# A change to a kernel

A Trainium2 kernel in raw Bass. Each change is traced through the code before it is run; then its result is given, and at the end why.

## The inputs

From the reference program:

~~~python
kernel_name = 'mk_cond_resid_d1_seqx_r2_8d1098'
_drawn_inputs = setup_inputs
def setup_inputs(seed: int=0):
    np.random.seed(seed)
    _w = jnp.asarray
    def _rec_inputs():
        import jax
        import jax.numpy as jnp
        _rk = jax.random.key(seed)
        x = -0.0003929 + 0.9999 * jax.random.normal(jax.random.fold_in(_rk, 1), (64, 128, 2048), jnp.float32)
        _lenS = 128 - jax.random.randint(jax.random.fold_in(_rk, 7), (64,), 0, max(1, 128 // 4) + 1, jnp.int32)
        _lenS2 = 128 - jax.random.randint(jax.random.fold_in(_rk, 8), (64,), 0, max(1, 128 // 4) + 1, jnp.int32)
        itok_B_8_3872 = jax.random.randint(jax.random.fold_in(_rk, 11), (64,), 8, 3873, jnp.int32)
        return (x, itok_B_8_3872)
    x, itok_B_8_3872 = _rec_inputs()
    def _L0_cond_setup():
        import math
        import jax, jax.numpy as jnp
        import numpy as np
        H, N, B, L = (128, 64, 16, 2048)
        DT_MIN, DT_MAX = (0.001, 0.1)
        def _get_kernel(log_dt, C, log_A_real, A_imag, length):
            Cc = C[..., 0] + 1j * C[..., 1]
            dt = jnp.exp(log_dt)
            A = -jnp.exp(log_A_real) + 1j * A_imag
            dtA = A * dt[:, None]
            P = dtA[:, :, None] * jnp.arange(length, dtype=jnp.float32)
            Cs = Cc * (jnp.exp(dtA) - 1.0) / A
            K = 2.0 * jnp.einsum('hn,hnl->hl', Cs, jnp.exp(P)).real
            return K
        key = jax.random.key(seed)
        ks = jax.random.split(key, 6)
        u = jax.random.normal(ks[0], (B, H, L), dtype=jnp.float32)
        length = jax.random.randint(ks[1], (B,), 0, L)
        log_dt = jax.random.uniform(ks[2], (H,), dtype=jnp.float32) * (math.log(DT_MAX) - math.log(DT_MIN)) + math.log(DT_MIN)
        C = jax.random.normal(ks[3], (H, N, 2), dtype=jnp.float32)
        log_A_real = jnp.log(0.5 * jnp.ones((H, N), dtype=jnp.float32))
        A_imag = math.pi * jnp.broadcast_to(jnp.arange(N, dtype=jnp.float32), (H, N))
        D = jax.random.normal(ks[4], (H,), dtype=jnp.float32)
        return {'u': u, 'length': length, 'log_dt': log_dt, 'C': C, 'log_A_real': log_A_real, 'A_imag': A_imag, 'D': D}
    _L0_cond_all = _L0_cond_setup()
    _L0_cond_in = {k: v for k, v in _L0_cond_all.items() if k in ('log_dt', 'C', 'log_A_real', 'A_imag', 'D')}
    del _L0_cond_all
    return {'x': x, 'itok_B_8_3872': itok_B_8_3872, 'L0_cond_log_dt': _L0_cond_in['log_dt'], 'L0_cond_C': _L0_cond_in['C'], 'L0_cond_log_A_real': _L0_cond_in['log_A_real'], 'L0_cond_A_imag': _L0_cond_in['A_imag'], 'L0_cond_D': _L0_cond_in['D']}
def setup_inputs(seed=0):
    import zlib
    import numpy as np
    out = dict(_drawn_inputs(seed))
    spreads = {'L0_cond_log_A_real': (-0.6931471824645996, 0.2)}
    factors = {}
    for name, (base, spread) in spreads.items():
        noise = np.random.default_rng([zlib.crc32(name.encode()), seed]).standard_normal(out[name].shape)
        drawn = base * np.exp(spread * noise) if base else spread * noise
        out[name] = jnp.asarray(drawn.astype(out[name].dtype))
    for name, factor in factors.items():
        out[name] = (out[name] * factor).astype(out[name].dtype)
    return out
~~~

## The kernel

This version passes the check below. Parts that the changes do not touch are left out, as marked.

~~~python
import math
from contextlib import ExitStack
import concourse.bass as bass
from concourse import mybir
ALU = mybir.AluOpType
ACT = mybir.ActivationFunctionType
F32 = mybir.dt.float32
F32R = mybir.dt.float32r
I32 = mybir.dt.int32
B, H, L, N = 64, 128, 2048, 64
P = 128
BLK = 128
CHUNK = 2 * BLK
HALF = L // 2
CPH = HALF // CHUNK
NC = 2 * CPH
SQ = 16
SLOTS = 6
GROUPS = H // SLOTS
KROW = 384
PAD = BLK - 1
POWERS = [2 ** k for k in range(11)]
# ... lines 23 to 37 stand in the diff
T_END = len(STEPS)
WARM_TABLES, WARM_LOOP, WARM_SCAN = 32, 18, 10
BY_VECTOR = [20, 21, 23, 26, 29, 31, 33]
def s4d_kernel(nc, x, length, log_dt, C, log_A_real, A_imag, D, out):
    ctx = ExitStack()
    with ctx:
        def sb(name, shape, dt=F32):
            return ctx.enter_context(nc.sbuf_tensor(name, shape, dt))
        def sem(name):
            return ctx.enter_context(nc.semaphore(name))
        krows = nc.dram_tensor("krows", [H, KROW], F32)
        prm = sb("prm", [P, 1 + N])
        cin = sb("cin", [P, 2 * N])
        aim = sb("aim", [P, N])
        dall = sb("dall", [P, H])
        dsel = sb("dsel", [P, 1])
        ilen = sb("ilen", [P, 1], I32)
        flen = sb("flen", [P, 1])
        ex0 = sb("ex0", [P, 1 + N])
        wide = sb("wide", [P, 3 * NPOW * N])
        em1 = sb("em1", [P, N])
# ... lines 59 to 68 stand in the diff
        B2 = sb("B2", [P, H, SQ])
        q1 = sb("q1", [P, NPOW * N])
# ... lines 71 to 91 stand in the diff
        flo = [sb(f"flo{i}", [P, CHUNK], F32R) for i in range(2)]
        traw = [sb(f"traw{i}", [P, CHUNK]) for i in range(2)]
        thi = [sb(f"thi{i}", [P, CHUNK], F32R) for i in range(2)]
        tlo = [sb(f"tlo{i}", [P, CHUNK], F32R) for i in range(2)]
        npn = NPOW * N
        def view(t, a=0):
            return t[:, a:a + npn].rearrange("p (k n) -> p k n", n=N)
        arg = view(q4)
        lre = view(lre_flat[:])
        NB = room[:].rearrange("p s t -> p (s t)").rearrange("p (i c n) -> p i c n", i=SQ, n=N)
        NX = xall[:, 3:SLOTS, :].rearrange("p s t -> p (s t)").rearrange("p (i c n) -> p i c n", i=SQ, n=N)
        w2_flat = W2[:].rearrange("p a h i -> p (a h i)")
        mag, sn, sh = (view(w2_flat, q * npn) for q in range(3))
        ang, lim = view(wide), view(wide, npn)
# ... lines 106 to 108 left out
        xt = [bank("xt_even"), bank("xt_odd")]
        vb = [bank(f"v{i}") for i in range(2)]
        yb = [[bank(f"y{i}{k}") for k in range(2)] for i in range(2)]
        pro = [vb[0], vb[1], yb[0][0], yb[0][1], yb[1][0], yb[1][1]]
        l1r, norm, g_re, g_im, t1, t2, t3 = (small[:, i, :] for i in range(7))
        ar, ai = ex0[:, 1:1 + N], aim[:]
# ... lines 115 to 126 left out
        s_g = sem("s_g")
        s_nb = sem("s_nb")
        s_ny = sem("s_ny")
        s_nx = sem("s_nx")
        s_nxp = sem("s_nxp")
# ... lines 132 to 141 stand in the diff
        s_kz = sem("s_kz")
        s_kd = sem("s_kd")
        s_x = [sem(f"s_x{i}") for i in range(SLOTS)]
        s_out = [sem(f"s_out{i}") for i in range(SLOTS)]
        s_t = [sem(f"s_t{i}") for i in range(2)]
# ... lines 147 to 169 stand in the diff
            for j in range(SLOTS):
                body(0, j)
            with eng.Fori(1, GROUPS - 1) as g:
                for j in range(SLOTS):
                    body(g, j)
            for h in range((GROUPS - 1) * SLOTS, H):
                body(h // SLOTS, h % SLOTS)
        def e_bank(j):
            return yb[(j + 1) % 2][1][:, 0:2 * P]
        def on(g, j, d):
# ... lines 180 to 185 stand in the diff
            return slice(SQ // 2, SQ) if n == 0 else slice(0, SQ // 2)
        def level(eng, link, table, re, im, first, temps, k, lo=0, hi=N):
            m = 2 ** k
            old, new = slice(SQ - m, SQ), slice(SQ - 2 * m, SQ - m)
            c, s = (t[:, first + k, lo:hi].unsqueeze(1).broadcast_to([P, m, hi - lo]) for t in (lre, lim))
            rc, is_, rs, ic = (t[:, 0:(hi - lo) * m].rearrange("p (m n) -> p m n", m=m) for t in temps)
            eng.tensor_tensor(rc, table[:, old, re, lo:hi], c, ALU.mult)
            eng.tensor_tensor(is_, table[:, old, im, lo:hi], s, ALU.mult)
            eng.tensor_tensor(rs, table[:, old, re, lo:hi], s, ALU.mult)
            link(eng.tensor_tensor(ic, table[:, old, im, lo:hi], c, ALU.mult))
            eng.tensor_tensor(table[:, new, re, lo:hi], rc, is_, ALU.subtract)
            return eng.tensor_tensor(table[:, new, im, lo:hi], rs, ic, ALU.add)
        def minus(eng, table, n):
            return eng.tensor_scalar(table[:, half(n), 2, :], table[:, half(n), 0, :], -1.0, None, ALU.mult)
        def filled(eng, t):
            eng.wait_ge(s_fill[t % BANKS], t // BANKS + 1)
        def four(t):
            return pro[t % BANKS][:].rearrange("p (i h) -> p i h", h=H)
        def place(t):
# ... lines 205 to 207 left out
            whole = {"Y1": W1[:, 1], "Y2": W2[:, 1], "X1": W1[:, 0], "X2": W2[:, 0], "B1": B1[:], "B2": B2[:],
                     "bsel": bsel[:], "R": RV[:]}[table]
# ... lines 210 to 212 left out
        def _(sp):
            sp.dma_start(prm[:, 0:1], log_dt.rearrange("(h a) -> h a", a=1)).then_inc(s_prm, 16)
            sp.dma_start(prm[:, 1:1 + N], log_A_real).then_inc(s_prm, 16)
            sp.dma_start(cin[:], C.rearrange("h n c -> h (n c)")).then_inc(s_ca, 16)
            sp.dma_start(aim[:], A_imag).then_inc(s_ca, 16)
            sp.dma_start(dall[:], D.rearrange("(a h) -> a h", a=1).broadcast_to([P, H])).then_inc(s_len, 16)
            for f in range(2):
                sp.dma_start(ilen[f * B:(f + 1) * B, :], length.rearrange("(b a) -> b a", a=1)).then_inc(s_len, 16)
            def load_x(g, j):
                for f in range(2):
                    sp.dma_start(xs[j][f * B:(f + 1) * B, :].rearrange("p (m t) -> p m t", t=CHUNK),
                                 x_v[chan(g, j), f]).then_inc(s_x[j], 16)
# ... lines 225 to 229 left out
            def load_t(g, j):
                src = bass.AP(krows.ap().tensor, chan(g, j) * KROW, [[1, P], [1, CHUNK]])
                sp.dma_start(traw[j % 2][:], src).then_inc(s_t[j % 2], 16)
# ... lines 233 to 237 left out
            for c in range(8):
                dst = bass.AP(krows.ap().tensor, c * KROW, [[SQ, SQ], [8 * KROW, SQ], [1, SQ]])
                sp.dma_start(dst, ksb[c * SQ:(c + 1) * SQ, :, c * SQ:(c + 1) * SQ]).then_inc(s_kd, 16)
# ... lines 241 to 244 left out
            def slot(g, j):
                h = chan(g, j)
                if exists(g, j, 3):
                    if exists(g, j, -3):
                        sp.wait_ge(s_out[(j + 3) % SLOTS], 32 * on(g, j, 3)[0])
                    load_x(*on(g, j, 3))
                if exists(g, j, 2):
                    sp.wait_ge(s_intra, h + 1)
                    load_t(*on(g, j, 2))
                if exists(g, j, -1):
                    sp.wait_ge(s_pred, 2 * h)
                    store(*on(g, j, -1))
            filled(sp, T_END - 1)
            groups(sp, slot)
            last = ((H - 1) // SLOTS, (H - 1) % SLOTS)
            for part in range(2):
                sp.wait_ge(s_pred, 2 * H - 1 + part)
                store(*last, slice(part * CPH // 2, (part + 1) * CPH // 2))
            for j in range(SLOTS):
                sp.wait_ge(s_out[j], 32 * len(range(j, H, SLOTS)) + (32 if j == last[1] else 0))
        @block.gpsimd
        def _(pool):
            done = [0]
            def link(ins):
                done[0] += 1
                ins.then_inc(s_gp, 1)
                pool.wait_ge(s_gp, done[0])
            link(pool.memset(zpad[:], 0.0))
# ... lines 273 to 279 stand in the diff
            pool.wait_ge(s_ex0, 1)
            pool.wait_ge(s_ca, 16 * 2)
            c_re = cin[:].rearrange("p (n c) -> p c n", c=2)[:, 0, :]
            c_im = cin[:].rearrange("p (n c) -> p c n", c=2)[:, 1, :]
            pool.tensor_tensor(t1, ar, ar, ALU.mult)
            link(pool.tensor_tensor(t2, ai, ai, ALU.mult))
            pool.tensor_tensor(norm, t1, t2, ALU.add).then_inc(s_norm, 1)
            link(pool.tensor_tensor(t3, c_im, ai, ALU.mult))
            link(pool.tensor_tensor(g_re, c_re, ar, ALU.mult))
            link(pool.tensor_tensor(g_re, t3, g_re, ALU.subtract))
            link(pool.tensor_tensor(t3, c_im, ar, ALU.mult))
            link(pool.tensor_tensor(g_im, c_re, ai, ALU.mult))
            link(pool.tensor_tensor(g_im, g_im, t3, ALU.add))
            pool.wait_ge(s_norm, 2)
            pool.tensor_tensor(g_re, g_re, norm, ALU.mult).then_inc(s_g, 1)
            pool.tensor_tensor(g_im, g_im, norm, ALU.mult).then_inc(s_g, 1)
# ... lines 296 to 299 left out
            temps = [room_x[:, q * SQ // 2 * N:(q + 1) * SQ // 2 * N] for q in range(4)]
            link(level(pool, link, NB, 1, 2, 0, temps, 0))
            link(level(pool, link, NB, 1, 2, 0, temps, 1))
            level(pool, link, NB, 1, 2, 0, temps, 2).then_inc(s_nb, 1)
            pool.wait_ge(s_nb, 1)
            level(pool, link, NB, 1, 2, 0, temps, 3).then_inc(s_nb, 1)
            pool.wait_ge(s_nx, 1)
            part = SQ // 2 * (N - XSPLIT)
            temps = [wide[:, a:a + part] for a in (0, part, 2 * npn, 2 * npn + part)]
# ... lines 309 to 319 stand in the diff
                b2 = B2[:, h].unsqueeze(1).unsqueeze(1).broadcast_to([P, 2, SQ, SQ])
                if exists(g, j, -1):
# ... lines 322 to 350 stand in the diff
            act.activation(sh.rearrange("p k n -> p (k n)"), flat, ACT.Sin, scale=0.5).then_inc(s_sin, 1)
            act.wait_ge(s_lam, 1)
            copy(NX[:, SQ - 1, 0, :], lre[:, 0, :])
            copy(NX[:, SQ - 1, 1, :], lim[:, 0, :]).then_inc(s_xini, 1)
            def outer(n):
                act.wait_ge(s_nb, n + 1)
                copy(NB[:, half(n), 0, :], NB[:, half(n), 1, :]).then_inc(s_bdup, 1)
                copy(NB[:, half(n), 3, :], NB[:, half(n), 2, :]).then_inc(s_bdup, 1)
            def take(first, last):
                for t in range(first, last + 1):
                    if t not in BY_VECTOR:
                        filled(act, t)
                        copy(place(t), four(t)).then_inc(s_free[t % BANKS], 1)
            take(0, 1)
# ... lines 365 to 382 stand in the diff
                    act.wait_ge(s_y, 2 * chan(g, j) - 2)
                copy(fhi[j % 2][:], pf[j % 2][:, 1, ::-1]).then_inc(s_fhi, 1)
# ... lines 385 to 417 stand in the diff
        def _(dve):
            done = [0]
            def link(ins):
                done[0] += 1
                ins.then_inc(s_dve, 1)
# ... lines 423 to 431 stand in the diff
            ROUND = 1.5 * 2.0 ** 23
            def reduced(step, k, r, src):
                if step == 0:
                    return dve.tensor_scalar(r, src, -87.0, 87.0, ALU.max, ALU.min)
                if step == 1:
                    return dve.tensor_scalar(k, r, LOG2E, ROUND, ALU.mult, ALU.add)
                if step == 2:
                    return dve.tensor_scalar(k, k, ROUND, None, ALU.subtract)
                part = LN2A if step == 3 else LN2B
                return dve.scalar_tensor_tensor(out=r, in0=k, scalar=-part, in1=r, op0=ALU.mult, op1=ALU.add)
            def series(q, k, r, two_k):
                dve.tensor_scalar(two_k.bitcast(I32), k, 127.0, float(2 ** 23), ALU.add, ALU.mult)
                link(dve.tensor_scalar(q, r, 1.0 / math.factorial(7), None, ALU.mult))
                for d in range(6, 0, -1):
                    link(dve.scalar_tensor_tensor(out=q, in0=q, scalar=1.0 / math.factorial(d), in1=r,
                                                  op0=ALU.add, op1=ALU.mult))
            def times_two_k(dst, q, two_k):
                return dve.scalar_tensor_tensor(out=dst, in0=q, scalar=1.0, in1=two_k, op0=ALU.add, op1=ALU.mult)
            def combine(lo, hi):
                m, s, f, re, im, t = (v[:, lo:hi, :] for v in (mag, sh, sn, lre, lim, view(q1)))
                link(dve.scalar_tensor_tensor(out=t, in0=s, scalar=-2.0, in1=s, op0=ALU.mult, op1=ALU.mult))
                dve.tensor_tensor(im, m, f, ALU.mult)
                link(dve.tensor_tensor(t, m, t, ALU.mult))
                dve.tensor_tensor(re, m, t, ALU.add).then_inc(s_lam, 1)
            dve.wait_ge(s_prm, 16 * 2)
            k, r, q = whole[:, 0:1 + N], q2[:, 0:1 + N], q3[:, 0:1 + N]
# ... lines 458 to 464 left out
            dve.tensor_scalar(arg[:, 0, :], ex0[:, 1:1 + N], dt, -1.0, ALU.mult, ALU.mult).then_inc(s_arg, 1)
            link(dve.tensor_scalar(ang[:, 0, :], aim[:], dt, None, ALU.mult))
# ... lines 467 to 485 left out
            k, r, q, src = whole[:, 0:n], q2[:, 0:n], q3[:, 0:n], arg[:, 0:len(POWERS[::2]), :].rearrange("p k n -> p (k n)")
# ... lines 487 to 492 left out
            dve.engine_nop().then_inc(s_ang, 1)
# ... lines 494 to 496 left out
            link(times_two_k(mag[:, 0:NPOW:2, :], q.rearrange("p (k n) -> p k n", n=N),
                             k.rearrange("p (k n) -> p k n", n=N)))
            dve.tensor_scalar(norm, norm, 2.0, None, ALU.mult).then_inc(s_norm, 1)
            link(dve.tensor_tensor(mag[:, 1:NPOW:2, :], mag[:, 0:NPOW - 1:2, :], mag[:, 0:NPOW - 1:2, :], ALU.mult))
            dve.wait_ge(s_sin, 1)
            combine(0, R_POW)
            link(dve.tensor_tensor(q[:, 0:N], q[:, 0:N], k[:, 0:N], ALU.mult))
            link(dve.scalar_tensor_tensor(out=em1[:], in0=k[:, 0:N], scalar=-1.0, in1=q[:, 0:N],
                                          op0=ALU.add, op1=ALU.add))
            dve.wait_ge(s_lam, 1)
            l1i = lim[:, 0, :]
            dve.wait_ge(s_g, 2)
            dve.tensor_tensor(t1, l1i, g_im, ALU.mult)
            dve.tensor_tensor(t3, l1i, g_re, ALU.mult)
            link(dve.tensor_tensor(l1r, em1[:], q1[:, 0:N], ALU.add))
            dve.tensor_tensor(t2, l1r, g_re, ALU.mult)
            link(dve.tensor_tensor(l1r, l1r, g_im, ALU.mult))
            dve.tensor_tensor(NY[:, SQ - 1, 1, :], t2, t1, ALU.add)
            link(dve.tensor_tensor(NY[:, SQ - 1, 0, :], t3, l1r, ALU.subtract))
            temps = [q1, q2, q3, q4]
            link(level(dve, link, NY, 1, 0, A_POW, temps, 0))
            link(level(dve, link, NY, 1, 0, A_POW, temps, 1))
            level(dve, link, NY, 1, 0, A_POW, temps, 2).then_inc(s_ny, 1)
            dve.wait_ge(s_ny, 1)
            minus(dve, NY, 0).then_inc(s_yneg, 1)
            level(dve, link, NY, 1, 0, A_POW, temps, 3).then_inc(s_ny, 1)
            dve.wait_ge(s_ny, 2)
            minus(dve, NY, 1).then_inc(s_yneg, 1)
            combine(R_POW, NPOW)
            dve.wait_ge(s_xini, 1)
            link(level(dve, link, NX, 0, 1, A_POW, temps, 0))
            link(level(dve, link, NX, 0, 1, A_POW, temps, 1))
            level(dve, link, NX, 0, 1, A_POW, temps, 2).then_inc(s_nx, 1)
# ... lines 530 to 540 stand in the diff
            dve.wait_ge(s_len, 48)
            dve.wait_ge(s_pool0, 1)
            dve.tensor_copy(flen[:], ilen[:])
            link(dve.tensor_reduce(dsel[:], ident[:, SQ - 1:P:SQ], mybir.AxisListType.X, ALU.add))
            link(dve.tensor_scalar(dall[:], dall[:], 1.0, dsel[:, 0:1], ALU.add, ALU.mult))
            def take(t):
                filled(dve, t)
                dve.tensor_copy(place(t), four(t)).then_inc(s_free[t % BANKS], 1)
            k0 = ksb[:].rearrange("p g (c i) -> p g c i", i=SQ)[:, :, :, SQ - 1]
            for t in BY_VECTOR:
                take(t)
                if t == T_K + 2:
                    for k in range(T_K, T_K + 4):
# ... lines 554 to 608 stand in the diff
                dve.wait_ge(s_y, 2 * H - 1 + part)
                choose((H - 1) // SLOTS, (H - 1) % SLOTS, part)
        @block.tensor
        def _(pe):
            pe.wait_ge(s_pool0, 1)
            def keep_warm(n, bank):
                for _ in range(n):
# ... lines 616 to 621 stand in the diff
                mm.then_inc(s_tr, 1)
            def turn_e(g, j):
                pe.wait_ge(s_pf, chan(g, j) + 1)
                if exists(g, j, -3):
                    pe.wait_ge(s_pred, 2 * chan(g, j) - 4)
                pe.transpose(e_bank(j)[:, 0:P], pf[j % 2][:, 0, 0:P], ident[:])
                pe.transpose(e_bank(j)[:, P:2 * P], pf[j % 2][:, 0, P:2 * P], ident[:]).then_inc(s_et, 1)
            def three(o, a_hi, a_lo, b_hi, b_lo, start, stop):
                pe.matmul(o, a_hi, b_hi, start=start, stop=False, skip_group_check=True)
                pe.matmul(o, a_hi, b_lo, start=False, stop=False, skip_group_check=True)
# ... lines 632 to 658 stand in the diff
                k, b = j % 2, slice(c * P, (c + 1) * P)
                if c == 0:
# ... lines 661 to 672 stand in the diff
            def from_state(g, j, c):
# ... lines 674 to 680 stand in the diff
            def slot(g, j):
                here, one, two = (g, j), on(g, j, 1), on(g, j, 2)
# ... lines 683 to 730 stand in the diff
                for t in range(first, last + 1):
                    name, i = STEPS[t]
                    if t >= BANKS:
# ... lines 734 to 740 stand in the diff
                        mm = pe.transpose(pro[t % BANKS][:, r * P:(r + 1) * P], src.rearrange("p c n -> p (c n)"),
                                          ident[:])
                    mm.then_inc(s_fill[t % BANKS], 1)
            turn_x(0, 0, 0)
            turn_x(0, 0, 1)
            pe.wait_ge(s_lam, 1)
            keep_warm(WARM_TABLES, pro[BANKS - 1])
# ... lines 748 to 761 left out
            for t in (T_BSEL - 1, T_BSEL):
                pe.wait_ge(s_free[t % BANKS], t // BANKS + 1)
            for g in range(H // 8):
                t = T_K + g // 4
                if g % 4 == 0:
                    pe.wait_ge(s_free[t % BANKS], t // BANKS)
                mm = pe.matmul(pro[t % BANKS][:, (g % 4) * P:(g % 4 + 1) * P],
                               W1[:, 1, 8 * g:8 * g + 8, :].rearrange("p c i -> p (c i)"),
                               bsel[:, 8 * g:8 * g + 8, :].rearrange("p c i -> p (c i)"), start=True, stop=True)
                if g % 4 == 3:
# ... lines 772 to 778 stand in the diff
            keep_warm(WARM_LOOP, vb[1])
            turn_e(0, 0)
            slot(-1, SLOTS - 1)
            groups(pe, slot)
# ... lines 783 to 798 left out
~~~

## The check

Each version is built for the chip and then run in the instruction-level simulator with its race detector on. The run must end, and the outputs must be finite and agree with the reference within bounds. A version can fail by a data race, a semaphore race, a deadlock, NaN or inf, wrong values, a read of memory that it has not written, or a refusal by the build. The simulator fills memory that was never written with NaN and refuses most reads of bytes that still belong to an earlier tile.

## Change 1, to the kernel above

~~~diff
--- before.py
+++ after.py
@@ -23,15 +23,14 @@
 NPOW = len(POWERS)
 R_POW = POWERS.index(CHUNK)
 A_POW = POWERS.index(SQ)
-ZCOLS = [(1, 7), (2, 6), (3, 5), (5, 8)]
-HOPS = [(1, 7, 1), (1, 6, 2), (0, 4, 4)]
+EVERY = (NC - 1) * B
 XSPLIT = 40
 BANKS = 6
 STEPS = [("Y1", 8), ("Y1", 12), ("bsel", 8), ("bsel", 12), ("Y1", 0), ("Y1", 4),
          ("B1", 8), ("B1", 12), ("B2", 8), ("B2", 12), ("Y2", 0), ("Y2", 4), ("Y2", 8), ("Y2", 12),
          ("bsel", 0), ("bsel", 4), ("X1", 8), ("X2", 8), ("X1", 12), ("X2", 12),
          ("B1", 0), ("B1", 4), ("B2", 0), ("B2", 4), ("K", 0), ("K", 4), ("K", 8), ("K", 12),
-         ("X1", 0), ("X2", 0), ("X1", 4), ("X2", 4), ("R", 0), ("R", 4), ("R", 8)]
+         ("X1", 0), ("X2", 0), ("X1", 4), ("X2", 4), ("R", 0), ("R", 4)]
 T_BSEL = STEPS.index(("bsel", 4))
 T_K = STEPS.index(("K", 0))
 T_R = STEPS.index(("R", 0))
@@ -59,10 +58,9 @@
         small = sb("small", [P, 7, N])
         lre_flat = sb("lre", [P, NPOW * N])
         NY = sb("NY", [P, SQ, 3, N])
-        NR = sb("NR", [P, 3, 2, 3, N])
+        NR = sb("NR", [P, 3, 4, N])
         ksb = sb("ksb", [P, SQ, P])
         ident = sb("ident", [P, P])
-        dmask = sb("dmask", [P, N])
         W1 = sb("W1", [P, 2, H, SQ])
         W2 = sb("W2", [P, 2, H, SQ])
         B1 = sb("B1", [P, H, SQ])
@@ -71,21 +69,24 @@
         q2 = sb("q2", [P, NPOW * N])
         q3 = sb("q3", [P, NPOW * N])
         q4 = sb("q4", [P, NPOW * N])
-        RV = sb("RV", [P, H, 12])
+        RV = sb("RV", [P, H, 8])
         bsel = sb("bsel", [P, H, SQ])
         zpad = sb("zpad", [P, PAD])
         mask = sb("mask", [P, HALF], I32)
         xall = sb("xall", [P, SLOTS, HALF])
         xs = [xall[:, i, :] for i in range(SLOTS)]
         room = sb("room", [P, 8, NC * B])
-        uhi = [[sb(f"uhi{i}{p}", [P, NC * B], F32R) for p in range(2)] for i in range(2)]
-        ulo = [[sb(f"ulo{i}{p}", [P, NC * B], F32R) for p in range(2)] for i in range(2)]
-        uod = [sb("uod0", [P, NC * B]), room[:, 4]]
+        uhi = [sb(f"uhi{i}", [P, NC * B], F32R) for i in range(3)]
+        ulo = [sb(f"ulo{i}", [P, NC * B], F32R) for i in range(3)]
+        uod = [sb("uod0", [P, NC * B]), room[:, 4], sb("uod2", [P, NC * B])]
+        zf = [room[:, i] for i in range(2)]
+        turned = [room[:, 2 + i, 0:EVERY].rearrange("p (j b) -> p j b", b=B) for i in range(2)]
+        mid = [sb(f"mid{i}", [P, 3, B]) for i in range(2)]
         zhi = [sb(f"zhi{i}", [P, NC * B], F32R) for i in range(2)]
         zlo = [sb(f"zlo{i}", [P, NC * B], F32R) for i in range(2)]
-        ehi = [sb(f"ehi{i}", [P, 2 * P], F32R) for i in range(2)]
-        elo = [sb(f"elo{i}", [P, 2 * P], F32R) for i in range(2)]
-        rot = [sb(f"rot{i}", [P, 12, N], F32R) for i in range(2)]
+        ehi = [sb(f"ehi{i}", [P, P], F32R) for i in range(2)]
+        elo = [sb(f"elo{i}", [P, P], F32R) for i in range(2)]
+        eod = [sb(f"eod{i}", [P, P]) for i in range(2)]
         tw1, tw2 = (room[:, i].rearrange("p (a b c) -> p a b c", a=2, b=SQ) for i in (5, 6))
         pf = [sb("pf0", [P, 2, CHUNK]), room[:, 7].rearrange("p (a q) -> p a q", a=2)]
         fhi = [sb(f"fhi{i}", [P, CHUNK], F32R) for i in range(2)]
@@ -132,10 +133,9 @@
         s_yneg = sem("s_yneg")
         s_xneg = sem("s_xneg")
         s_bdup = sem("s_bdup")
-        s_rlo = sem("s_rlo")
         s_fill = [sem(f"s_fill{b}") for b in range(BANKS)]
         s_free = [sem(f"s_free{b}") for b in range(BANKS)]
-        s_rhi = sem("s_rhi")
+        s_rot = sem("s_rot")
         s_kfin = sem("s_kfin")
         s_xini = sem("s_xini")
         s_gpa = sem("s_gpa")
@@ -147,23 +147,33 @@
         s_tr = sem("s_tr")
         s_et = sem("s_et")
         s_in = sem("s_in")
-        s_l = sem("s_l")
+        s_turn1 = sem("s_turn1")
+        s_mid1 = sem("s_mid1")
+        s_pairs = sem("s_pairs")
+        s_turn2 = sem("s_turn2")
+        s_mid2 = sem("s_mid2")
+        s_fours = sem("s_fours")
+        s_mid3 = sem("s_mid3")
+        s_evens = sem("s_evens")
+        s_turn4 = sem("s_turn4")
+        s_mid4 = sem("s_mid4")
+        s_states = sem("s_states")
         s_intra = sem("s_intra")
         s_y = sem("s_y")
-        s_uhi = [sem(f"s_uhi{p}") for p in range(2)]
-        s_ulo = [sem(f"s_ulo{p}") for p in range(2)]
+        s_uhi = sem("s_uhi")
+        s_ulo = sem("s_ulo")
         s_uod = sem("s_uod")
         s_zhi = sem("s_zhi")
         s_zlo = sem("s_zlo")
         s_ehi = sem("s_ehi")
         s_elo = sem("s_elo")
+        s_eod = sem("s_eod")
         s_fhi = sem("s_fhi")
         s_flo = sem("s_flo")
         s_thi = sem("s_thi")
         s_tlo = sem("s_tlo")
         s_pred = sem("s_pred")
         s_pf = sem("s_pf")
-        s_r = sem("s_r")
         x_v = x.rearrange("b h (m f t) -> h f b m t", f=2, t=CHUNK)
         o_v = out.rearrange("b h (m f t) -> h f b m t", f=2, t=CHUNK)
         def groups(eng, body):
@@ -180,6 +190,8 @@
             return g + (j + d) // SLOTS, (j + d) % SLOTS
         def chan(g, j):
             return g * SLOTS + j
+        def chunks(t):
+            return t[:, 0:NC * B].rearrange("p (c b) -> p c b", b=B)
         def exists(g, j, d):
             return not isinstance(g, int) or 0 <= chan(g, j) + d < H
         def half(n):
@@ -273,7 +285,6 @@
             link(pool.memset(ident[:], 0.0))
             link(pool.affine_select(out=ident[:], in_=ident[:], compare_op=ALU.not_equal, fill=1.0, base=0,
                                     pattern=[[-1, P]], channel_multiplier=1))
-            link(pool.tensor_tensor(dmask[:], ident[:, 0:N], ident[:, N:2 * N], ALU.add))
             link(pool.iota(mask[0:B, :], pattern=[[2 * CHUNK, CPH], [1, CHUNK]], base=0, channel_multiplier=0))
             link(pool.iota(mask[B:P, :], pattern=[[2 * CHUNK, CPH], [1, CHUNK]], base=CHUNK, channel_multiplier=0))
             pool.engine_nop().then_inc(s_pool0, 1)
@@ -309,11 +320,18 @@
             level(pool, link, NX, 0, 1, A_POW, temps, 3, XSPLIT, N).then_inc(s_nxp, 1)
             for t in range(T_R - BANKS, T_R):
                 pool.wait_ge(s_free[t % BANKS], t // BANKS + 1)
+            def f_low(g, j):
+                pool.wait_ge(s_fhi, chan(g, j) + 1)
+                if exists(g, j, -2):
+                    pool.wait_ge(s_y, 2 * chan(g, j) - 2)
+                pool.tensor_tensor(flo[j % 2][:], pf[j % 2][:, 1, ::-1], fhi[j % 2][:].bitcast(F32),
+                                   ALU.subtract).then_inc(s_flo, 1)
+            def t_low(g, j):
+                pool.wait_ge(s_thi, chan(g, j) + 1)
+                pool.tensor_tensor(tlo[j % 2][:], traw[j % 2][:, ::-1], thi[j % 2][:].bitcast(F32),
+                                   ALU.subtract).then_inc(s_tlo, 1)
             def channel(g, j):
                 h, k = chan(g, j), j % 2
-                if exists(g, j, -2):
-                    pool.wait_ge(s_et, h - 1)
-                    pool.wait_ge(s_flo, h - 1)
                 w1 = W1[:, :, h].unsqueeze(3).broadcast_to([P, 2, SQ, SQ])
                 w2 = W2[:, :, h].unsqueeze(3).broadcast_to([P, 2, SQ, SQ])
                 b1 = B1[:, h].unsqueeze(1).unsqueeze(1).broadcast_to([P, 2, SQ, SQ])
@@ -322,29 +340,34 @@
                     pool.wait_ge(s_pf, h)
                 pool.tensor_tensor(tw1[:], w1, b1, ALU.mult).then_inc(s_gpa, 1)
                 pool.tensor_tensor(tw2[:], w2, b2, ALU.mult).then_inc(s_gpa, 1)
+                if exists(g, j, -2):
+                    f_low(*on(g, j, -2))
+                    pool.wait_ge(s_et, h - 1)
+                    pool.wait_ge(s_flo, h - 1)
                 pool.wait_ge(s_gpa, 2 * h + 2)
                 pool.tensor_tensor(pf[k][:], tw1[:].rearrange("p a b c -> p a (b c)"),
                                    tw2[:].rearrange("p a b c -> p a (b c)"), ALU.subtract).then_inc(s_pf, 1)
                 if exists(g, j, -2):
-                    pool.wait_ge(s_l, 3 * h - 3)
-                if not exists(g, j, -1):
-                    for t in range(T_R, T_END):
-                        pool.wait_ge(s_free[t % BANKS], t // BANKS + 1)
-                pool.tensor_tensor(rot[k][:], dmask[:].unsqueeze(1).broadcast_to([P, 12, N]),
-                                   RV[:, h].unsqueeze(2).broadcast_to([P, 12, N]), ALU.mult).then_inc(s_r, 1)
+                    t_low(*on(g, j, -2))
             groups(pool, channel)
+            for h in (H - 2, H - 1):
+                f_low(h // SLOTS, h % SLOTS)
+                t_low(h // SLOTS, h % SLOTS)
         @block.scalar
         def _(act):
             def copy(dst, src):
                 return act.activation(dst, src, ACT.Copy)
-            def x_high(g, j, par):
-                act.wait_ge(s_tr, 2 * chan(g, j) + 1 + par)
-                copy(uhi[j % 2][par][:], xt[par][:]).then_inc(s_uhi[par], 1)
+            def x_high(g, j):
+                act.wait_ge(s_tr, 2 * chan(g, j) + 1)
+                copy(uhi[j % 3][:], xt[0][:]).then_inc(s_uhi, 1)
+            def x_odd(g, j):
+                act.wait_ge(s_tr, 2 * chan(g, j) + 2)
+                copy(uod[j % 3][:], xt[1][:]).then_inc(s_uod, 1)
             act.wait_ge(s_arg, 1)
             for k in range(1, len(POWERS[::2])):
                 act.activation(arg[:, k, :], arg[:, 0, :], ACT.Copy, scale=float(POWERS[2 * k])).then_inc(s_arg, 1)
-            x_high(0, 0, 0)
-            x_high(0, 0, 1)
+            x_high(0, 0)
+            x_odd(0, 0)
             act.wait_ge(s_ang, 1)
             flat = ang.rearrange("p k n -> p (k n)")
             act.activation(sn.rearrange("p k n -> p (k n)"), flat, ACT.Sin)
@@ -365,18 +388,18 @@
             outer(0)
             take(2, 3)
             act.wait_ge(s_lam, 2)
-            copy(NR[:, :, 0, 0, :].bitcast(F32R), lim[:, R_POW:, :]).then_inc(s_rhi, 1)
-            copy(NR[:, :, 0, 1, :].bitcast(F32R), lre[:, R_POW:, :]).then_inc(s_rhi, 1)
-            act.activation(NR[:, :, 0, 2, :].bitcast(F32R), lim[:, R_POW:, :], ACT.Copy, scale=-1.0).then_inc(s_rhi, 1)
+            copy(NR[:, :, 0, :], lre[:, R_POW:, :]).then_inc(s_rot, 1)
+            copy(NR[:, :, 1, :], lre[:, R_POW:, :]).then_inc(s_rot, 1)
+            act.activation(NR[:, :, 2, :], lim[:, R_POW:, :], ACT.Copy, scale=-1.0).then_inc(s_rot, 1)
+            copy(NR[:, :, 3, :], lim[:, R_POW:, :]).then_inc(s_rot, 1)
             take(4, 13)
             outer(1)
             take(14, T_END - 1)
-            def x_odd(g, j):
-                act.wait_ge(s_ulo[1], chan(g, j) + 1)
-                copy(uod[j % 2][:], xt[1][:]).then_inc(s_uod, 1)
             def e_high(g, j):
                 act.wait_ge(s_et, chan(g, j) + 1)
-                copy(ehi[j % 2][:], e_bank(j)).then_inc(s_ehi, 1)
+                copy(ehi[j % 2][:], e_bank(j)[:, 0:P]).then_inc(s_ehi, 1)
+            def e_odd(g, j):
+                copy(eod[j % 2][:], e_bank(j)[:, P:2 * P]).then_inc(s_eod, 1)
             def f_high(g, j):
                 act.wait_ge(s_pf, chan(g, j) + 1)
                 if exists(g, j, -2):
@@ -385,33 +408,44 @@
             def t_high(g, j):
                 act.wait_ge(s_t[j % 2], 16 * (chan(g, 0) // 2 + j // 2 + 1))
                 copy(thi[j % 2][:], traw[j % 2][:, ::-1]).then_inc(s_thi, 1)
-            def z_high(g, j, level):
-                h = chan(g, j)
-                if level:
-                    act.wait_ge(s_l, 3 * h + level)
-                else:
-                    act.wait_ge(s_in, h + 1)
-                a, b = (B * c for c in ZCOLS[level])
-                copy(zhi[j % 2][:, a:b], vb[j % 2][:, a:b]).then_inc(s_zhi, 1)
+            def turned_halves(dst, src):
+                copy(dst[0:N], src[N:P])
+                return copy(dst[N:P], src[0:N])
+            def turn_odds(g, j):
+                act.wait_ge(s_in, chan(g, j) + 1)
+                v = chunks(vb[j % 2])
+                copy(chunks(zf[j % 2])[:, 1], v[:, 1])
+                turned_halves(turned[j % 2][:, 0:3], v[:, 1:6:2]).then_inc(s_turn1, 1)
+            def turn_pairs(g, j):
+                act.wait_ge(s_pairs, chan(g, j) + 1)
+                turned_halves(turned[j % 2][:, 3:5], chunks(zf[j % 2])[:, 2:5:2]).then_inc(s_turn2, 1)
+            def turn_evens(g, j):
+                act.wait_ge(s_evens, chan(g, j) + 1)
+                turned_halves(turned[j % 2][:, 0:3], chunks(zf[j % 2])[:, 2:7:2]).then_inc(s_turn4, 1)
+            def z_high(g, j):
+                act.wait_ge(s_states, chan(g, j) + 1)
+                copy(zhi[j % 2][:, B:], zf[j % 2][:, B:]).then_inc(s_zhi, 1)
             def slot(g, j):
-                one, two = on(g, j, 1), on(g, j, 2)
-                has1, has2 = exists(g, j, 1), exists(g, j, 2)
+                here, one, two = (g, j), on(g, j, 1), on(g, j, 2)
+                has0, has1, has2 = exists(g, j, 0), exists(g, j, 1), exists(g, j, 2)
+                if has0:
+                    turn_evens(*here)
                 if has1:
                     f_high(*one)
-                    x_odd(*one)
-                    z_high(*one, 0)
+                    turn_odds(*one)
                     t_high(*one)
-                    z_high(*one, 1)
+                if has0:
+                    z_high(*here)
                 if has2:
+                    x_high(*two)
                     e_high(*two)
+                    e_odd(*two)
                 if has1:
-                    z_high(*one, 2)
+                    turn_pairs(*one)
                 if has2:
-                    x_high(*two, 0)
-                    x_high(*two, 1)
-                if has1:
-                    z_high(*one, 3)
+                    x_odd(*two)
             e_high(0, 0)
+            e_odd(0, 0)
             slot(-1, SLOTS - 1)
             groups(act, slot)
         @block.vector
@@ -423,9 +457,9 @@
                 dve.wait_ge(s_dve, done[0])
             def less(dst, src, high):
                 return dve.tensor_tensor(dst, src, high.bitcast(F32), ALU.subtract)
-            def x_low(g, j, par):
-                dve.wait_ge(s_uhi[par], chan(g, j) + 1)
-                less(ulo[j % 2][par][:], xt[par][:], uhi[j % 2][par][:]).then_inc(s_ulo[par], 1)
+            def x_low(g, j):
+                dve.wait_ge(s_uhi, chan(g, j) + 1)
+                less(ulo[j % 3][:], xt[0][:], uhi[j % 3][:]).then_inc(s_ulo, 1)
             LOG2E = 1.0 / math.log(2.0)
             LN2A = 0.693359375
             LN2B = math.log(2.0) - LN2A
@@ -530,11 +564,6 @@
             dve.wait_ge(s_nx, 1)
             minus(dve, NX, 0).then_inc(s_xneg, 1)
             level(dve, link, NX, 0, 1, A_POW, temps, 3, 0, XSPLIT).then_inc(s_nx, 1)
-            dve.wait_ge(s_rhi, 3)
-            for plane, src in ((0, lim), (1, lre)):
-                dve.tensor_tensor(NR[:, :, 1, plane, :], src[:, R_POW:, :], NR[:, :, 0, plane, :],
-                                  ALU.subtract).then_inc(s_rlo, 1)
-            dve.tensor_tensor(NR[:, :, 1, 2, :], NR[:, :, 0, 0, :], lim[:, R_POW:, :], ALU.subtract).then_inc(s_rlo, 1)
             dve.wait_ge(s_nx, 2)
             dve.wait_ge(s_nxp, 1)
             minus(dve, NX, 1).then_inc(s_xneg, 1)
@@ -554,55 +583,69 @@
                         dve.wait_ge(s_free[k % BANKS], k // BANKS + 1)
                     dve.tensor_tensor(k0, k0, dall[:].rearrange("p (g c) -> p g c", c=8),
                                       ALU.add).then_inc(s_kfin, 1)
-            x_low(0, 0, 0)
-            x_low(0, 0, 1)
+            x_low(0, 0)
             for k in range(2):
                 dve.memset(zhi[k][:, 0:B].bitcast(F32), 0.0)
                 dve.memset(zlo[k][:, 0:B].bitcast(F32), 0.0)
             link(dve.tensor_scalar(mask[:], mask[:], flen[:, 0:1], None, ALU.is_lt))
             def e_low(g, j):
                 dve.wait_ge(s_ehi, chan(g, j) + 1)
-                less(elo[j % 2][:], e_bank(j), ehi[j % 2][:]).then_inc(s_elo, 1)
-            def f_low(g, j):
-                dve.wait_ge(s_fhi, chan(g, j) + 1)
-                less(flo[j % 2][:], pf[j % 2][:, 1, ::-1], fhi[j % 2][:]).then_inc(s_flo, 1)
-            def t_low(g, j):
-                dve.wait_ge(s_thi, chan(g, j) + 1)
-                less(tlo[j % 2][:], traw[j % 2][:, ::-1], thi[j % 2][:]).then_inc(s_tlo, 1)
-            def z_low(g, j, level):
-                a, b = (B * c for c in ZCOLS[level])
-                dve.wait_ge(s_zhi, 4 * chan(g, j) + level + 1)
-                less(zlo[j % 2][:, a:b], vb[j % 2][:, a:b], zhi[j % 2][:, a:b]).then_inc(s_zlo, 1)
+                less(elo[j % 2][:], e_bank(j)[:, 0:P], ehi[j % 2][:]).then_inc(s_elo, 1)
             def choose(g, j, part):
                 a = part * 512
+                dve.engine_nop()
                 dve.copy_predicated(xs[j][:, a:a + 512], mask[:, a:a + 512], yb[j % 2][part][:]).then_inc(s_pred, 1)
+            def times(out, src, h, k, other):
+                return dve.scalar_tensor_tensor(out=out, in0=src, scalar=RV[:, h, k:k + 1], in1=other,
+                                                op0=ALU.mult, op1=ALU.add)
+            def pairs(g, j):
+                h, v, z, m, w = chan(g, j), chunks(vb[j % 2]), chunks(zf[j % 2]), mid[j % 2], turned[j % 2]
+                dve.wait_ge(s_turn1, h + 1)
+                times(m[:], w[:, 0:3], h, 1, v[:, 2:7:2]).then_inc(s_mid1, 1)
+                dve.wait_ge(s_mid1, h + 1)
+                times(z[:, 2:7:2], v[:, 1:6:2], h, 0, m[:]).then_inc(s_pairs, 1)
+            def fours(g, j):
+                h, z, m, w = chan(g, j), chunks(zf[j % 2]), mid[j % 2], turned[j % 2]
+                dve.wait_ge(s_turn2, h + 1)
+                times(m[:, 0:2], w[:, 3:5], h, 3, z[:, 4:7:2]).then_inc(s_mid2, 1)
+                dve.wait_ge(s_mid2, h + 1)
+                times(z[:, 6:3:-2], z[:, 4:1:-2], h, 2, m[:, 1::-1]).then_inc(s_fours, 1)
+                dve.wait_ge(s_fours, h + 1)
+                times(m[:, 2], w[:, 3], h, 5, z[:, 6]).then_inc(s_mid3, 1)
+                dve.wait_ge(s_mid3, h + 1)
+                times(z[:, 6], z[:, 2], h, 4, m[:, 2]).then_inc(s_evens, 1)
+            def odds(g, j):
+                h, v, z, m, w = chan(g, j), chunks(vb[j % 2]), chunks(zf[j % 2]), mid[j % 2], turned[j % 2]
+                dve.wait_ge(s_turn4, h + 1)
+                times(m[:], w[:, 0:3], h, 1, v[:, 3:8:2]).then_inc(s_mid4, 1)
+                dve.wait_ge(s_mid4, h + 1)
+                times(z[:, 3:8:2], z[:, 2:7:2], h, 0, m[:]).then_inc(s_states, 1)
+            def z_low(g, j):
+                dve.wait_ge(s_zhi, chan(g, j) + 1)
+                less(zlo[j % 2][:, B:], zf[j % 2][:, B:], zhi[j % 2][:, B:]).then_inc(s_zlo, 1)
             def slot(g, j):
                 h = chan(g, j)
-                one, two, back = on(g, j, 1), on(g, j, 2), on(g, j, -1)
-                has1, has2, hasb = exists(g, j, 1), exists(g, j, 2), exists(g, j, -1)
+                here, one, two, back = (g, j), on(g, j, 1), on(g, j, 2), on(g, j, -1)
+                has0, has1, has2, hasb = exists(g, j, 0), exists(g, j, 1), exists(g, j, 2), exists(g, j, -1)
                 if hasb:
+                    dve.wait_ge(s_y, 2 * h - 1)
+                    choose(*back, 0)
                     dve.wait_ge(s_y, 2 * h)
+                    choose(*back, 1)
+                if has0:
+                    odds(*here)
                 if has1:
-                    f_low(*one)
-                if hasb:
-                    choose(*back, 0)
-                if has1:
-                    z_low(*one, 0)
-                if hasb:
-                    choose(*back, 1)
-                if has1:
-                    t_low(*one)
-                    z_low(*one, 1)
+                    pairs(*one)
+                if has0:
+                    z_low(*here)
                 if has2:
+                    x_low(*two)
                     e_low(*two)
                 if has1:
-                    z_low(*one, 2)
-                if has2:
-                    x_low(*two, 0)
-                    x_low(*two, 1)
-                if has1:
-                    z_low(*one, 3)
+                    fours(*one)
             e_low(0, 0)
+            for t in range(T_R, T_END):
+                dve.wait_ge(s_free[t % BANKS], t // BANKS + 1)
             slot(-1, SLOTS - 1)
             groups(dve, slot)
             for part in range(2):
@@ -616,6 +659,8 @@
                     pe.transpose(bank[:, 0:P], ident[:], ident[:])
             def turn_x(g, j, par):
                 pe.wait_ge(s_x[j], 32 * (g + 1))
+                if exists(g, j, -1):
+                    pe.wait_ge(s_uod if par else s_ulo, chan(g, j))
                 for c in range(CPH):
                     b = 2 * c + par
                     mm = pe.transpose(xt[par][:, c * P:(c + 1) * P], xs[j][:, b * BLK:(b + 1) * BLK], ident[:])
@@ -632,27 +677,18 @@
                 return pe.matmul(o, a_lo, b_hi, start=False, stop=stop, skip_group_check=True)
             def chunk_sums(g, j):
                 h, k = chan(g, j), j % 2
-                cols = slice(0, (NC - 1) * B)
+                cols = slice(0, EVERY)
+                v = vb[k][:, B:NC * B]
+                pe.wait_ge(s_uhi, h + 1)
                 pe.wait_ge(s_elo, h + 1)
+                pe.wait_ge(s_ulo, h + 1)
                 if exists(g, j, -2):
-                    pe.wait_ge(s_zlo, 4 * h - 4)
-                for par in range(2):
-                    pe.wait_ge(s_ulo[par], h + 1)
-                    e = slice(par * P, (par + 1) * P)
-                    mm = three(vb[k][:, B:NC * B], ehi[k][:, e], elo[k][:, e], uhi[k][par][:, cols],
-                               ulo[k][par][:, cols], par == 0, False)
-                mm.then_inc(s_in, 1)
-            def hop(g, j, level):
-                h, k = chan(g, j), j % 2
-                if level == 0:
-                    pe.wait_ge(s_r, h + 1)
-                pe.wait_ge(s_zlo, 4 * h + level + 1)
-                a, b, by = HOPS[level]
-                w = [rot[k][:, 4 * level + 2 * i:4 * level + 2 * i + 2, :].rearrange("p c n -> p (c n)")
-                     for i in range(2)]
-                cols = slice(B * a, B * b)
-                three(vb[k][:, B * (a + by):B * (b + by)], w[0], w[1], zhi[k][:, cols], zlo[k][:, cols], False,
-                      level == 2).then_inc(s_l, 1)
+                    pe.wait_ge(s_mid4, h - 1)
+                three(v, ehi[k][:], elo[k][:], uhi[j % 3][:, cols], ulo[j % 3][:, cols], True, False)
+                pe.wait_ge(s_eod, h + 1)
+                pe.wait_ge(s_uod, h + 1)
+                pe.matmul(v, eod[k][:], uod[j % 3][:, cols], start=False, stop=True,
+                          skip_group_check=True).then_inc(s_in, 1)
             def y_cols(g, j, c):
                 return yb[j % 2][c // 2][:, (c % 2) * CHUNK:(c % 2 + 1) * CHUNK]
             def toep_even(g, j, c):
@@ -661,12 +697,10 @@
                     pe.wait_ge(s_tlo, chan(g, j) + 1)
                     if exists(g, j, -2):
                         pe.wait_ge(s_pred, 2 * chan(g, j) - 2)
-                three(y_cols(g, j, c), uhi[k][0][:, b], ulo[k][0][:, b], thi[k][:], tlo[k][:], c % 2 == 0, False)
+                three(y_cols(g, j, c), uhi[j % 3][:, b], ulo[j % 3][:, b], thi[k][:], tlo[k][:], c % 2 == 0, False)
             def toep_odd(g, j, c):
                 k, b = j % 2, slice(c * P, (c + 1) * P)
-                if c == 0:
-                    pe.wait_ge(s_uod, chan(g, j) + 1)
-                mm = pe.matmul(y_cols(g, j, c)[:, BLK:2 * BLK], uod[k][:, b], traw[k][:, :BLK - 1:-1], start=False,
+                mm = pe.matmul(y_cols(g, j, c)[:, BLK:2 * BLK], uod[j % 3][:, b], traw[k][:, :BLK - 1:-1], start=False,
                                stop=False, skip_group_check=True)
                 if c == CPH - 1:
                     mm.then_inc(s_intra, 1)
@@ -674,7 +708,7 @@
                 k, b = j % 2, slice(c * P, (c + 1) * P)
                 if c == 0:
                     pe.wait_ge(s_flo, chan(g, j) + 1)
-                    pe.wait_ge(s_zlo, 4 * chan(g, j) + 4)
+                    pe.wait_ge(s_zlo, chan(g, j) + 1)
                 mm = three(y_cols(g, j, c), zhi[k][:, b], zlo[k][:, b], fhi[k][:], flo[k][:], False, c % 2 == 1)
                 if c % 2:
                     mm.then_inc(s_y, 1)
@@ -683,48 +717,21 @@
                 has0, has1, has2 = exists(g, j, 0), exists(g, j, 1), exists(g, j, 2)
                 if has1:
                     chunk_sums(*one)
-                if not has0:
-                    keep_warm(WARM_SCAN, vb[1])
-                if has0 and exists(g, j, -1):
-                    toep_even(*here, 0)
-                    toep_odd(*here, 0)
-                    toep_even(*here, 1)
-                    toep_odd(*here, 1)
-                    toep_even(*here, 2)
-                if has0 and not exists(g, j, -1):
-                    toep_even(*here, 3)
-                if has1:
-                    hop(*one, 0)
-                if has0 and exists(g, j, -1):
-                    toep_odd(*here, 2)
-                    toep_even(*here, 3)
+                if has2:
+                    turn_x(*two, 0)
+                    turn_x(*two, 1)
                 if has0:
-                    toep_odd(*here, 3)
+                    for c in range(2):
+                        toep_even(*here, c)
+                        toep_odd(*here, c)
                 if has2:
                     turn_e(*two)
-                    turn_x(*two, 0)
-                if not has0:
-                    toep_even(*one, 0)
-                    toep_odd(*one, 0)
-                if has1:
-                    hop(*one, 1)
-                if has2:
-                    turn_x(*two, 1)
-                if not has0:
-                    toep_even(*one, 1)
-                    toep_odd(*one, 1)
                 if has0:
-                    from_state(*here, 0)
-                    from_state(*here, 1)
-                if has1:
-                    hop(*one, 2)
-                if not has0:
-                    pe.wait_ge(s_elo, chan(*two) + 1)
-                    toep_even(*one, 2)
-                    toep_odd(*one, 2)
-                if has0:
-                    from_state(*here, 2)
-                    from_state(*here, 3)
+                    for c in range(2, CPH):
+                        toep_even(*here, c)
+                        toep_odd(*here, c)
+                    for c in range(CPH):
+                        from_state(*here, c)
             natural = {"Y1": (NY, 1), "Y2": (NY, 0), "X1": (NX, 0), "X2": (NX, 1), "B1": (NB, 0), "B2": (NB, 2),
                        "bsel": (NB, 1)}
             def turn(first, last):
@@ -734,7 +741,8 @@
                         pe.wait_ge(s_free[t % BANKS], t // BANKS)
                     for r in range(4):
                         if name == "R":
-                            src = NR[:, i // 4, r // 2, 1 - r % 2:3 - r % 2, :]
+                            n = min(i + r, 5)
+                            src = NR[:, n // 2, 2 * (n % 2):2 * (n % 2) + 2, :]
                         else:
                             table, plane = natural[name]
                             src = table[:, i + r, plane:plane + 2, :]
@@ -772,7 +780,7 @@
                     mm.then_inc(s_fill[t % BANKS], 1)
             pe.wait_ge(s_xneg, 2)
             turn(T_K + 4, T_R - 1)
-            pe.wait_ge(s_rlo, 3)
+            pe.wait_ge(s_rot, 4)
             turn(T_R, T_END - 1)
             for t in range(T_END - BANKS, T_END):
                 pe.wait_ge(s_free[t % BANKS], t // BANKS + 1)
~~~

### Trace

1. Hunks in order.
 - Constants: `EVERY` = 448; STEPS loses `("R", 8)`, so T_END is 34.
 - NR becomes [P,3,4,N], RV 8 columns; `dmask`, `rot` go.
 - uhi/ulo/uod become rings of three; zf and turned live in `room[:, 0..3]`; `mid`, `eod` are new.
 - Semaphores for the scan replace `s_l`, `s_r`, `s_rhi`, `s_rlo`.
 - Pool: `f_low`, `t_low` arrive, `rot` goes.
 - Scalar: `x_odd`, `e_odd`, turning copies, one `z_high`.
 - Vector: scan by `times`, one `z_low`, separate waits for `choose`.
 - Tensor: waits in `turn_x`, new `chunk_sums`, no `hop`, new slot order, new R source.

2. Tables. STEPS gives K at 24..27, R at 32 and 33. BY_VECTOR ends in 33, below 34. R sources use n = 0,1,2,3, then 4,5,5,5; pair 2q is (re, re), pair 2q+1 is (-im, im), for powers 256, 512, 1024. Act writes four planes after `s_lam` 2, and PE waits `s_rot` 4. The vector queue waits for the frees of tiles 32 and 33, both at 6, before `RV` is used. Every column is written before it is read.

3. Algebra of the scan. `turned` swaps halves, so re·z + (∓im)·turned is the complex product that the old `rot` columns formed. `pairs` gives chunks 2, 4, 6 as R·v1+v2, R·v3+v4, R·v5+v6. `fours` writes indices 6, 4 from 4, 2 with mids 1, 0. Does chunk 4 get overwritten before its read? The first 64 elements read it, the next 64 write it, and two-tensor operations have no split-port mode, so the order holds. Then R4·z2 completes z6, and `odds` fills 3, 5, 7. The states are right.

4. Reads after writes on the vector queue. m is followed by `s_mid1`, `s_mid2`, `s_mid3`, `s_mid4` waits; z passes through `s_turn2`, `s_fours`, `s_turn4`, `s_zhi`. For h = 0 each threshold is 1, for h = 127 it is 128, with one increment per channel. Closed.

5. Reuse of zf, turned and vb. Act's `turn_odds` for h+2 writes zf chunk 1: may `z_low` of h still read it? `f_high` for h+2 waits `s_y` at 2h+2, and those products waited `s_zlo` at h+1. `turned` 0:3 was last read by mid4 of h; `chunk_sums` of h+2 waits `s_mid4` at h+1 before `s_in`. The same wait protects the vb bank. The old NB bytes beneath `room` are finished before fill 32, which act awaited in `take(14, T_END - 1)`.

6. Rings of three. SLOTS is 6, so j % 3 equals h % 3. Writing uhi of h+2 replaces h-1: act has passed `f_high` of h+1 with `s_y` at 2h, so y of h-1 is complete. uod follows on the same queue, and ulo waits on `s_uhi`. `turn_x` of h waits `s_ulo` or `s_uod` at h, so xt is free.

7. Pool halves. In `channel(h)`, `f_low(h-2)` waits `s_fhi` h-1 and `s_y` 2h-6, releasing flo of h-4. `t_low` follows it, after the same y wait. `load_t` two channels later waits `s_intra`, which follows `tlo` use. The last two channels are served after the loop.

8. Deadlock. First trip: PE `chunk_sums(0)` needs e and u parts of 0, all queued earlier on act and vector; `turn_e(1)` needs pf(1), which pool makes without `f_low`; toeplitz(0) needs tlo(0), from `channel(2)`, which needs fhi(0) from act's slot -1. Middle h: the scan needs `s_in` of h+1, issued at the head of PE slot h; `turn_x(h+2, 1)` needs `x_odd(h+1)`, in act slot h-1. Last trip: without `one` and `two`, of the scan only the tail remains. No cycle appears.

9. y banks. `turn_e(h+2)` writes `yb[(h+1) % 2][1]`, after `s_pred` at 2h. Toeplitz of h+1 writes there only after `chunk_sums(h+2)` waited `s_elo` and `s_eod`. `choose` part 0 reads bank 0 while PE writes bank 1. Separate banks.

10. The xt banks: xt[0] is read by `x_high`, then by `x_low` behind `s_uhi`. xt[1] now has one reader, `x_odd`; formerly `x_odd` waited `s_ulo[1]`, keeping it apart from the vector read. The vb bank is read by act in `turn_odds`, then by vector behind `s_turn1`; later act copies read zf in SBUF. Each keeps its readers apart.

11. The e bank. Are its readers kept apart too? Act runs `copy(ehi[j % 2][:], e_bank(j)[:, 0:P]).then_inc(s_ehi, 1)` and directly `copy(eod[j % 2][:], e_bank(j)[:, P:2 * P]).then_inc(s_eod, 1)`, with no wait. Vector runs `dve.wait_ge(s_ehi, chan(g, j) + 1)` and then reads `e_bank(j)[:, 0:P]`. For h = 0 both read `yb[1][1]`, columns 0..127 (bytes 0..511) on vector, 128..255 (bytes 512..1023) on act: one 2 KiB bank, all four quadrants. `s_ehi` = 1 fires when the first copy ends, about when `e_odd` may begin. Neither `e_low` waits `s_eod` nor `e_odd` waits `s_elo`. Only PE awaits both. In the previous version act made one copy of all 256 columns and vector followed it, so this overlap is new. The Trainium skill's PSUM page states that two engines on one bank and quadrant collide, read against read included, even at disjoint columns, and the chip does not arbitrate. The pair repeats for each of 128 channels.

12. Space and legality. rot (6144 bytes), 2048 each from RV, uhi, ulo and ehi/elo, and 1536 from NR go; mid 1536, uod2 2048, eod 1024 arrive, so the total falls. fp32 joins an fp32r group as `toep_odd` does, with the group check skipped. Pool operands are all SBUF.

13. Forecast. Values, counts and waits trace cleanly otherwise. The one open place is `e_odd` against `e_low`, unordered on every channel, and first met at `e_high(0, 0)`. A PSUM bank conflict between scalar and vector is expected; the remaining doubt is whether two reads are reported.

Verdict before the run: it fails with a data race (chance of passing: 23 in 100).

### Result

The version failed with a data race.

~~~text
PsumBankConflict: PSUM bank conflict (core 0): DVE READ(y11) and the earlier Activation READ(y11) both use PSUM bank 7, partitions 0-31, and nothing orders them: the earlier instruction is Activation instruction #48 and engine DVE is only synchronized with Activation instructions through #47.
Prior Instruction I-935 : ACT Activation out=[dt.float32@eod0_set:[[128, 128], [1, 128]]] in=[dt.float32@y11_set+128:[[512, 128], [1, 128]], 0, 1, 0] func=ActivationFunctionType.Copy  update:S[s_eod]++1
Current Instruction I-1731 : DVE TensorTensor wait:S[s_ehi]>=1 out=[dt.float32r@elo0_set:[[128, 128], [1, 128]]] in=[dt.float32@y11_set:[[512, 128], [1, 128]], dt.float32@ehi0_set:[[128, 128], [1, 128]]] op=AluOpType.subtract  update:S[s_elo]++1
~~~

## Trying a fix

Step 11 found this: Activation I-935 is `e_odd(0, 0)`, reading `y11` at offset 128 into `eod0`; DVE I-1731 is `e_low(0, 0)`, waiting only `s_ehi` at 1. A repair can order them; waiting on `s_eod` in `e_low` leaves the scalar queue unchanged.

~~~diff
--- before.py
+++ after.py
@@ -591,4 +591,5 @@
             def e_low(g, j):
                 dve.wait_ge(s_ehi, chan(g, j) + 1)
+                dve.wait_ge(s_eod, chan(g, j) + 1)
                 less(elo[j % 2][:], e_bank(j)[:, 0:P], ehi[j % 2][:]).then_inc(s_elo, 1)
             def choose(g, j, part):
~~~

`s_eod` reaches h + 1 when the second scalar copy of channel h ends, so the vector read follows both copies on every channel. `e_odd` directly follows `e_high` and waits for nothing of its own, so no cycle is added. The other PSUM readers stay ordered by `s_uhi`, `s_turn1`, `s_pred`. Numerical agreement and left-out lines are the remaining risk, since the run stopped early; a pass is likely. Chance of passing: 83 in 100.

The patched version passed the check.

The run confirms that waiting on `s_eod` in `e_low` removes the reported conflict and that nothing behind it fails in the simulator; the patched version was not run on a chip. The patch cures the fault and gives up only the overlap of `e_low` with `e_odd`. The kept wait on `s_ehi` is now redundant, since `e_odd` follows `e_high` on one in-order queue.

## Why change 1 failed

The deciding rule is in the message and on the Trainium skill's PSUM page: two engines that access one bank and quadrant at the same time collide, two reads and disjoint columns included. Before the change, `e_high` was the only scalar read of a channel's e tile in this bank, so the `s_ehi` that `e_low` awaited marked the end of all of it.

A chip would be exposed too: that page reports `PSUM_COLLISION` and mostly wrong data for colliding readers.

The trace in hindsight. Step 11 decided it: it compared the wait in `e_low` with the two queued scalar copies. Its columns 0..127 against 128..255, its bank and its count of 128 channels recount correctly. Step 10 also holds: the xt and vb banks keep their readers apart.

Step 13 left open "whether two reads are reported"; the message settles that they are. The pass of the patched version supports the value, ring and deadlock findings of steps 3 to 8 in the simulator, since the patch leaves those lines alone. Step 5 rests in part on left-out lines: the definition of `room_x` and some of the table turns are not printed.

To carry over. When one engine's read of a PSUM bank is split into two instructions, check that another engine's reader of the same bank and quadrant is ordered against both, even if its own columns were covered by the first: it can wait for the increment of the last one, or the last one can wait for it.
